# A change to a kernel

A Trainium2 kernel in Tile for eight cores. Each change is traced through the code before it is run; then its result is given, and at the end why.

## The inputs

From the reference program:

~~~python
kernel_name = 'mk_conv_preact_d1_conv_nchw256_r2_d849b3'
_drawn_inputs = setup_float32
def setup_float32(seed: int=0):
    np.random.seed(seed)
    _w = jnp.asarray
    def _rec_inputs():
        import jax
        import jax.numpy as jnp
        _gk = jax.random.key(0)
        x = -0.0002091 + 1 * jax.random.normal(jax.random.fold_in(_gk, 1), (32, 128, 56, 56), jnp.float32)
        return x
    x = _rec_inputs()
    def _L0_conv_setup():
        import jax, jax.numpy as jnp
        import numpy as np
        THRESHOLD = 0.05
        def _quantize(weight, Wp, Wn):
            max_val = jnp.max(jnp.abs(weight))
            safe_max = jnp.where(max_val > 0, max_val, jnp.ones_like(max_val))
            w_norm = jnp.where(max_val > 0, weight / safe_max, weight)
            delta = THRESHOLD * jnp.max(jnp.abs(w_norm))
            tern = jnp.where(w_norm > delta, 1.0, jnp.where(w_norm < -delta, -1.0, 0.0)).astype(weight.dtype)
            wq = jnp.where(tern > 0, Wp[0] * tern, jnp.where(tern < 0, Wn[0] * tern, tern))
            return wq
        key = jax.random.key(0)
        k1, k2, k3 = jax.random.split(key, 3)
        x = jax.random.normal(k1, (32, 128, 56, 56), dtype=jnp.float32)
        weight = jax.random.normal(k2, (128, 128, 3, 3), dtype=jnp.float32) * 0.05
        bias = jax.random.normal(k3, (128,), dtype=jnp.float32) * 0.01
        Wp = jnp.ones((1,), dtype=jnp.float32)
        Wn = jnp.ones((1,), dtype=jnp.float32)
        return {'x': x, 'weight': weight, 'bias': bias, 'Wp': Wp, 'Wn': Wn}
    _L0_conv_all = _L0_conv_setup()
    _L0_conv_in = {k: v for k, v in _L0_conv_all.items() if k in ('weight', 'bias', 'Wp', 'Wn')}
    del _L0_conv_all
    return {'x': x, 'L0_conv_weight': _L0_conv_in['weight'], 'L0_conv_bias': _L0_conv_in['bias'], 'L0_conv_Wp': _L0_conv_in['Wp'], 'L0_conv_Wn': _L0_conv_in['Wn']}
def setup_float32(seed=0):
    import zlib
    import numpy as np
    out = dict(_drawn_inputs(seed))
    spreads = {}
    factors = {'L0_conv_bias': 174.019}
    for name, (base, spread) in spreads.items():
        noise = np.random.default_rng([zlib.crc32(name.encode()), seed]).standard_normal(out[name].shape)
        drawn = base * np.exp(spread * noise) if base else spread * noise
        out[name] = jnp.asarray(drawn.astype(out[name].dtype))
    for name, factor in factors.items():
        out[name] = (out[name] * factor).astype(out[name].dtype)
    return out
def setup_inputs():
    return {k: jnp.asarray(v).astype(jnp.bfloat16) for k, v in setup_float32(0).items()}
~~~

## The kernel

This version passes the check below.

~~~python
import math
import numpy as np
import concourse.bass as bass
from concourse import mybir
from concourse.masks import make_identity
from concourse.libnrt import ArmIdentity, get_fabric
BF = mybir.dt.bfloat16
F32 = mybir.dt.float32
ACT = mybir.ActivationFunctionType
ALU = mybir.AluOpType
AX = mybir.AxisListType
ET = mybir.EngineType
N_CORES = 8
NS = 4
H = 56
HW = H * H
CH = 8 * H
NCH = HW // CH
PW = H + 2
EPS = 1e-5
THR = float(np.float32(0.05))
WH = 128 * 9 // 2
SW = 64
UNITS = [[(0, 5), (5, 5), (10, 6), (16, 6), (22, 6), (28, 7), (35, 7), (42, 7), (49, 7)]] + [[(8 * i, 8) for i in range(7)]] * 3
ROUNDS = [(0, r, n, 2 if r < 28 else 1) for r, n in UNITS[0]]
ROUNDS += [(1, r, n, 1) for r, n in UNITS[1]]
ROUNDS += [(2, r, n, 1) for r, n in ((0, 8), (8, 16), (24, 16), (40, 16))]
ROUNDS += [(3, r, n, 1) for r, n in ((0, 16), (16, 16), (32, 24))]
SLOT = [0, 1, 2, 0]
PART = [0, 0, 1, 1]
DUMMY_A, DUMMY_C = 20, 14
def input_shard_spec():
    return {"x": (("core_a", "core_b", "hbm"), None, None, None)}
_BY_LOGICAL = {}
def _chip(arm):
    if not _BY_LOGICAL:
        for k in range(128):
            a = ArmIdentity(k, n=128)
            _BY_LOGICAL[a.logical] = a.pa
    base = arm.logical - arm.logical % N_CORES
    return [_BY_LOGICAL[base + r] for r in range(N_CORES)]
def kernel(tc, ins, outs):
    nc = tc.nc
    x, w, bias = ins["x"], ins["L0_conv_weight"], ins["L0_conv_bias"]
    wp, wn = ins["L0_conv_Wp"], ins["L0_conv_Wn"]
    xv = x.rearrange("n c h w -> n c (h w)")
    ov = outs[0].rearrange("(r n) c h w -> n c r (h w)", n=NS)
    fabric = get_fabric()
    with tc.sbuf_pool(name="const", bufs=1) as cp, \
         tc.sbuf_pool(name="work", bufs=2) as wk, \
         tc.psum_pool(name="ps", bufs=5) as pp, \
         tc.psum_pool(name="ps1", bufs=1) as pt:
        xr = cp.tile([128, NS, HW], BF, name="xr")
        recv = cp.tile([128, 3, 7, HW], BF, name="recv")
        wraw = cp.tile([128, 128 * 9 + 2], BF, name="wraw")
        wq = cp.tile([128, 9, 128], BF, name="wq")
        wT = cp.tile([128, 9, 128], BF, name="wT")
        wb = cp.tile([128, 9, 128], BF, name="wb")
        wa = cp.tile([128, 9, 128], BF, name="wa")
        ident = cp.tile([128, 128], BF, name="ident")
        gm = cp.tile([128, 128], F32, name="gm")
        gmq = cp.tile([128, 128], F32, name="gmq")
        gmb = cp.tile([128, 128], BF, name="gmb")
        gmqb = cp.tile([128, 128], BF, name="gmqb")
        gsel = cp.tile([128, 32], F32, name="gsel")
        diag = cp.tile([128, 128], BF, name="diag")
        onesb = cp.tile([128, 128], BF, name="onesb")
        biasb = cp.tile([128, 1], BF, name="biasb")
        wpn = cp.tile([128, 2], BF, name="wpn")
        wpnf = cp.tile([128, 2], F32, name="wpnf")
        biasf = cp.tile([128, 1], F32, name="biasf")
        epst = cp.tile([128, 1], F32, name="epst")
        thr2 = cp.tile([128, 2], F32, name="thr2")
        junk = cp.tile([128, 7, CH], BF, name="junk")
        junkv = cp.tile([128, CH], BF, name="junkv")
        sq3 = cp.tile([128, CH], BF, name="sq3")
        sq6 = cp.tile([128, CH], BF, name="sq6")
        mx = cp.tile([128, 1], F32, name="mx")
        nm = cp.tile([128, 1], F32, name="nm")
        ex2 = cp.tile([128, 1], F32, name="ex2")
        mall = cp.tile([128, 1], F32, name="mall")
        dpn = cp.tile([128, 2], F32, name="dpn")
        asum = cp.tile([128, 6], F32, name="asum")
        xns = [cp.tile([128, PW * PW], BF, name=f"xn{i}") for i in range(2)]
        tpa = pt.tile([128, 3, 128], BF, name="tpa")
        tpb = pt.tile([128, 6, 128], BF, name="tpb")
        sm = pt.tile([128, 512], F32, name="sm")
        warm = pp.tile([128, 8, H], F32, name="cps")[:].rearrange("p a b -> p (a b)")[:, 0:128]
        xs, xq = (pp.tile([128, 8, H], F32, name="cps")[:].rearrange("p a b -> p (a b)")[:, 0:SW] for _ in range(2))
        def stats_chunk(st, j, i, c):
            nc.vector.bn_stats(out=st[:, i, :], in_=xr[:, j, c * CH:(c + 1) * CH])
        def chunk0(c):
            return xr[:, 0, c * CH:(c + 1) * CH]
        def square_act(c, o, hi=CH):
            nc.scalar.activation(out=junk[:, o, :hi], in_=chunk0(c)[:, :hi], func=ACT.Square, accum_out=asum[:, o:o + 1])
        def square_dve(c, o, lo):
            nc.vector.scalar_tensor_tensor(out=junkv[:, lo:], in0=chunk0(c)[:, lo:], scalar=1.0, in1=chunk0(c)[:, lo:],
                                           op0=ALU.mult, op1=ALU.mult, accum_out=asum[:, o:o + 1])
        def sum_pe(to, src, lhsT, lo=0, hi=CH // SW, first=False, last=False):
            for i in range(lo, hi):
                nc.tensor.matmul(to, lhsT=lhsT[:], rhs=src[:, i * SW:(i + 1) * SW], start=first and i == 0,
                                 stop=last and i == CH // SW - 1)
        def moments(mv, st, n):
            nc.vector.bn_aggr(out=mv, in_=st[:, :n, :].rearrange("p a b -> p (a b)"))
            nc.vector.scalar_tensor_tensor(out=mv[:, 1:2], in0=mv[:, 0:1], scalar=mv[:, 0:1], in1=mv[:, 1:2],
                                           op0=ALU.mult, op1=ALU.add)
        def coefs(gp):
            gs = wk.tile([128, 2], F32, name="gs")
            nc.vector.tensor_copy(gs[:], gp)
            ng = wk.tile([128, 4], F32, name="ng")
            nc.vector.scalar_tensor_tensor(out=ng[:, 0:1], in0=gs[:, 0:1], scalar=gs[:, 0:1], in1=gs[:, 1:2],
                                           op0=ALU.mult, op1=ALU.subtract)
            nc.scalar.activation(out=ng[:, 1:2], in_=ng[:, 0:1], func=ACT.Sqrt, bias=epst[:], scale=-1.0)
            nc.vector.reciprocal(out=ng[:, 2:3], in_=ng[:, 1:2])
            return gs, ng
        def nbias(gs, ng):
            nc.vector.scalar_tensor_tensor(out=ng[:, 3:4], in0=gs[:, 0:1], scalar=-1.0, in1=ng[:, 2:3],
                                           op0=ALU.mult, op1=ALU.mult)
        def xview(j):
            return xr[:, j, :].rearrange("p (h w) -> p h w", w=H)
        def pad(j):
            return xns[j % 2][:].rearrange("p (h w) -> p h w", w=PW)
        def norm_act(j, ng, a, b):
            nc.scalar.activation(out=pad(j)[:, 1 + a:1 + b, 1:57], in_=xview(j)[:, a:b, :], func=ACT.Identity,
                                 bias=ng[:, 3:4], scale=ng[:, 2:3])
        def conv(j, r, n):
            ps = pp.tile([128, 8, H], F32, name="cps")
            for k in range(9):
                kh, kw = divmod(k, 3)
                nc.tensor.matmul(ps[:, :n, :], lhsT=wq[:, k, :], rhs=pad(j)[:, r + kh:r + kh + n, kw:kw + H],
                                 start=(k == 0), stop=(k == 8))
            return ps
        def split_unit(r, n):
            m = (n + 1) // 2
            parts = [(r, r + m), (r + m, r + n)]
            banks = [pp.tile([128, 8, H], F32, name="cps")[:, :b - a, :] for a, b in parts]
            def tap(k, w, src, dr, dc):
                for (a, b), ps in zip(parts, banks):
                    nc.tensor.matmul(ps, lhsT=w, rhs=src[:, a + dr:b + dr, dc:dc + H], start=(k < 0), stop=(k == 8))
            tap(-1, ident[:], xview(0), 0, 0)
            def taps():
                for k in range(9):
                    tap(k, wq[:, k, :], pad(0), k // 3, k % 3)
                nc.scalar.activation(out=xview(0)[:, r:r + m, :], in_=banks[0], func=ACT.Identity, bias=biasf[:])
                return nc.vector.tensor_scalar(out=xview(0)[:, r + m:r + n, :], in0=banks[1], scalar1=biasf[:],
                                               scalar2=None, op0=ALU.add)
            return taps
        def evac(j, r, n, ps):
            xc = xr[:, j, r * H:(r + n) * H]
            return nc.vector.scalar_tensor_tensor(out=xc, in0=ps[:, :n, :].rearrange("p a b -> p (a b)"),
                                                  scalar=biasf[:], in1=xc, op0=ALU.add, op1=ALU.add)
        def load_last():
            q = HW // 4
            with tc.If(pid == 0) as root:
                nc.sync.dma_start(out=xr[:, 3, :], in_=xv[3, :, :])
            with root.Else():
                for i in range(4):
                    piece = nc.sync.dma_start(out=xr[:, 3, i * q:(i + 1) * q], in_=xv[3, :, i * q:(i + 1) * q])
                    tc.add_manual_dep(piece.ins, first_evacs[i].ins.name, mybir.DependencyInfo(
                        mybir.DependencyClass.Sync, mybir.DependencyReason.DATA), reason="send first")
        def dummy(n):
            for _ in range(n):
                nc.tensor.matmul(warm, lhsT=ident[:], rhs=ident[:], start=True, stop=True)
        with tc.manual_schedule(engines={ET.PE, ET.DVE, ET.Activation, ET.SP, ET.Pool}):
            def ld(eng, a, b):
                eng.dma_start(out=xr[:, 0, a * CH:b * CH], in_=xv[0, :, a * CH:b * CH])
            def col(v):
                return v.rearrange("(c o) -> c o", o=1)
            wf = w.rearrange("o i a b -> o (i a b)")
            nc.sync.dma_start(out=wraw[:, 0:WH], in_=wf[:, 0:WH])
            nc.scalar.dma_start(out=wraw[:, WH:2 * WH], in_=wf[:, WH:])
            ld(nc.sync, 0, 1)
            ld(nc.scalar, 1, 3)
            ld(nc.sync, 3, 5)
            nc.vector.memset(epst[:], EPS)
            nc.scalar.activation(out=dpn[:, 0:1], in_=epst[:], func=ACT.Sqrt)
            with nc.allow_non_contiguous_dma(reason="tiny parameter vectors"):
                nc.sync.dma_start(out=wpn[:, 1:2], in_=col(wn).to_broadcast([128, 1]))
                ld(nc.sync, 5, 7)
                nc.sync.dma_start(out=wpn[:, 0:1], in_=col(wp).to_broadcast([128, 1]))
                nc.sync.dma_start(out=xr[:, 1, :], in_=xv[1, :, :])
                nc.sync.dma_start(out=biasb[:], in_=col(bias))
            nc.sync.dma_start(out=xr[:, 2, :], in_=xv[2, :, :])
            pid = nc.sync.partition_id()
            nc.vector.memset(gsel[:], 0.25)
            nc.vector.memset(onesb[:], 1.0)
            nc.vector.memset(thr2[:, 0:1], THR)
            nc.vector.memset(thr2[:, 1:2], -THR)
            make_identity(nc, ident[:])
            nc.gpsimd.affine_select(out=gsel[:], in_=gsel[:], pattern=[[-4, 32]], compare_op=ALU.is_ge,
                                    fill=0.0, base=0, channel_multiplier=1)
            nc.gpsimd.affine_select(out=gsel[:], in_=gsel[:], pattern=[[4, 32]], compare_op=ALU.is_ge,
                                    fill=0.0, base=3, channel_multiplier=-1)
            gs4 = gsel[:].rearrange("p (g u) -> p g u", u=1).to_broadcast([128, 32, 4])
            def by_group(t):
                return t[:].rearrange("p (g u) -> p g u", u=4)
            nc.gpsimd.tensor_copy(out=by_group(gm), in_=gs4)
            nc.gpsimd.tensor_scalar(out=gmq[:], in0=gm[:], scalar1=float(HW), scalar2=0.0, op0=ALU.mult, op1=ALU.add)
            nc.gpsimd.tensor_copy(out=gmqb[:], in_=gmq[:])
            for t in xns:
                nc.vector.memset(t[:, 0:PW + 1], 0.0)
                nc.vector.memset(t[:, PW * PW - PW - 1:PW * PW], 0.0)
                edge = t[:, 2 * PW - 1:2 * PW - 1 + 56 * PW].rearrange("p (h w) -> p h w", w=PW)
                nc.vector.memset(edge[:, :, 0:2], 0.0)
            for _ in range(DUMMY_A):
                nc.tensor.matmul(warm, lhsT=onesb[:], rhs=onesb[:], start=True, stop=True)
            wv = wraw[:, 0:2 * WH].rearrange("o (i k) -> o i k", k=9)
            for k in range(9):
                nc.tensor.transpose(tpa[:, k, :] if k < 3 else tpb[:, k - 3, :], wv[:, :, k], ident[:])
            nc.vector.tensor_reduce(out=wraw[:, 2 * WH:2 * WH + 1], in_=wraw[:, 0:WH], axis=AX.X, op=ALU.max,
                                    apply_absolute_value=True)
            nc.vector.tensor_reduce(out=mx[:], in_=wraw[:, WH:2 * WH + 1], axis=AX.X, op=ALU.max,
                                    apply_absolute_value=True)
            nc.vector.tensor_copy(out=wT[:, 0:3, :], in_=tpa[:])
            nc.vector.tensor_scalar(out=diag[:], in0=ident[:], scalar1=mx[:], scalar2=None, op0=ALU.mult)
            nc.vector.tensor_copy(out=wT[:, 3:9, :], in_=tpb[:])
            nc.scalar.copy(by_group(gmb), gs4)
            square_act(0, 0)
            square_act(2, 1)
            square_act(1, 2)
            square_act(4, 3, 256)
            nc.scalar.copy(wpnf[:], wpn[:])
            square_act(5, 4)
            nc.gpsimd.tensor_tensor(out=sq3[:], in0=chunk0(3), in1=chunk0(3), op=ALU.mult)
            sum_pe(xs, chunk0(0), gmb, first=True)
            sum_pe(xs, chunk0(1), gmb, hi=2)
            nc.tensor.matmul(sm[:, 0:128], lhsT=onesb[:], rhs=diag[:], start=True, stop=True)
            sum_pe(xs, chunk0(1), gmb, lo=2)
            for c in range(2, 5):
                sum_pe(xs, chunk0(c), gmb)
            sum_pe(xs, chunk0(5), gmb)
            sum_pe(xs, chunk0(6), gmb, last=True)
            nc.vector.reduce_max(out=mall[:], in_=sm[:, 0:128], axis=AX.X)
            nc.vector.tensor_tensor(out=dpn[:], in0=mall[:].to_broadcast([128, 2]), in1=thr2[:], op=ALU.mult)
            square_dve(4, 5, 256)
            nc.vector.tensor_tensor(out=sq6[:], in0=chunk0(6), in1=chunk0(6), op=ALU.mult)
            sum_pe(xq, sq3, gmqb, first=True)
            sum_pe(xq, sq6, gmqb)
            nc.tensor.matmul(xq[:, 0:6], lhsT=gmq[:], rhs=asum[:], start=False, stop=True)
            nc.scalar.activation(out=junk[:, 5, 0:SW], in_=xs, func=ACT.Identity, scale=-1.0 / HW, accum_out=nm[:])
            nc.scalar.activation(out=junk[:, 6, 0:SW], in_=xq, func=ACT.Identity, scale=1.0 / (HW * HW), accum_out=ex2[:])
            taps = [split_unit(*t) for t in UNITS[0][:2]]
            dummy(DUMMY_C)
            def below(eng, src, a, b):
                eng.tensor_scalar(out=wb[:, a:b, :], in0=src[:, a:b, :], scalar1=dpn[:, 1:2],
                                  scalar2=wpnf[:, 1:2], op0=ALU.is_lt, op1=ALU.mult)
            def above(src, a, b):
                nc.vector.tensor_scalar(out=wa[:, a:b, :], in0=src[:, a:b, :], scalar1=dpn[:, 0:1],
                                        scalar2=wpnf[:, 0:1], op0=ALU.is_gt, op1=ALU.mult)
            def ternary(a, b):
                nc.vector.tensor_tensor(out=wq[:, a:b, :], in0=wa[:, a:b, :], in1=wb[:, a:b, :], op=ALU.subtract)
            below(nc.gpsimd, wT, 3, 6)
            below(nc.vector, wT, 0, 3)
            above(wT, 0, 9)
            ng = wk.tile([128, 4], F32, name="ng")
            nc.vector.scalar_tensor_tensor(out=ng[:, 0:1], in0=nm[:], scalar=nm[:], in1=epst[:], op0=ALU.mult,
                                           op1=ALU.subtract, reverse1=True)
            nc.scalar.activation(out=ng[:, 1:2], in_=ex2[:], func=ACT.Sqrt, bias=ng[:, 0:1])
            ternary(0, 3)
            below(nc.vector, wT, 6, 9)
            nc.vector.reciprocal(out=ng[:, 2:3], in_=ng[:, 1:2])
            nc.vector.tensor_scalar(out=pad(0)[:, 1:7, 1:57], in0=xview(0)[:, 0:6, :], scalar1=nm[:],
                                    scalar2=ng[:, 2:3], op0=ALU.add, op1=ALU.mult)
            nc.scalar.activation(out=ng[:, 3:4], in_=ng[:, 2:3], func=ACT.Identity, scale=nm[:])
            ternary(3, 6)
            ternary(6, 9)
            for a, b in [(6, 17)]:
                norm_act(0, ng, a, b)
            nc.scalar.copy(biasf[:], biasb[:])
            first_evacs = []
            for j in range(NS):
                if j == 2:
                    load_last()
                units = UNITS[j]
                todo = list(range(NCH))
                for u, (r, n) in enumerate(units):
                    if (j, u) == (0, 0):
                        done = taps[0]()
                        norm_act(0, ng, 17, 33)
                    elif (j, u) == (0, 1):
                        done = taps[1]()
                        norm_act(0, ng, 33, 49)
                        norm_act(0, ng, 49, 56)
                    else:
                        done = evac(j, r, n, conv(j, r, n))
                    if j == 0:
                        first_evacs.append(done)
                    if j + 1 == NS:
                        continue
                    if u == 0:
                        st = wk.tile([128, NCH, 6], F32, name="st")
                    if u >= len(units) - 7:
                        for c in todo[:2]:
                            stats_chunk(st, j + 1, c, c)
                        todo = todo[2:]
                    if u == len(units) - 4:
                        mv = wk.tile([128, 2], F32, name="mv")
                        moments(mv[:], st, NCH)
                    if u == len(units) - 3:
                        gp = sm[:, 138 + 2 * j:140 + 2 * j]
                        nc.tensor.matmul(gp, lhsT=gm[:], rhs=mv[:], start=True, stop=True)
                        gs, ng = coefs(gp)
                        nbias(gs, ng)
                        norm_act(j + 1, ng, 0, 28)
                        norm_act(j + 1, ng, 28, 56)
        groups = [list(range(N_CORES))]
        half = [(1, 4), (4, 8)]
        def px(r, n):
            return slice(r * H, (r + n) * H)
        for part in range(2):
            arrived, sent = (), ()
            rounds = [t for t in ROUNDS if PART[t[0]] == part]
            first = [sum(t[3] for t in rounds[:k]) for k in range(len(rounds))]
            used = sorted({SLOT[t[0]] for t in rounds})
            with tc.collective(replica_groups=groups, sems=sum(t[3] for t in rounds), stream=f"part{part}",
                               shared_outs=[recv[:, s, :, :] for s in used]) as cc:
                cc.wait_entry_barrier(synchronizes=[])
                for arm in tc.SwitchCoreId([ET.Pool], n=128):
                    rk = arm.logical % N_CORES
                    peers = _chip(arm)
                    root = peers[0]
                    masks = [fabric.get_dma_mask(p.rid, int(p.se_id), root.rid, int(root.se_id)) for p in peers]
                    for k, (j, r, n, ns) in enumerate(rounds):
                        if rk == 0:
                            for h, (lo, hi) in enumerate(half if ns == 2 else [(1, 8)]):
                                inc = sum(m.bit_count() for m in masks[lo:hi])
                                arrived += cc.wait_inc(cc.sems[first[k] + h], inc,
                                            acquire=[recv[:, SLOT[j], lo - 1:hi - 1, px(r, n)]]),
                        else:
                            h = 1 if ns == 2 and rk >= half[1][0] else 0
                            sent += cc.remote_dma(recv[:, SLOT[j], rk - 1, px(r, n)], xr[:, j, px(r, n)],
                                          remote_sem=cc.sems[first[k] + h], pid=root.pnc, routing_id=root.rid,
                                          dma_engine_mask=masks[rk]),
            def own(k):
                j, r, n, _ = rounds[k]
                nc.sync.dma_start(out=ov[j, :, 0, px(r, n)], in_=xr[:, j, px(r, n)])
            ahead = 2 if part == 0 else 0
            def put(k):
                j, r, n, ns = rounds[k]
                if k == 0:
                    own(0)
                if k < ahead:
                    own(k + 1)
                elif k > ahead:
                    own(k)
                for lo, hi in half if ns == 2 else [(1, 8)]:
                    nc.sync.dma_start(out=ov[j, :, lo:hi, px(r, n)], in_=recv[:, SLOT[j], lo - 1:hi - 1, px(r, n)])
            most = len(rounds) - part
            with tc.manual_schedule(engines={ET.SP}):
                with tc.If(pid == 0):
                    for k in range(most):
                        put(k)
                met = nc.sync.nop()
                for one in (arrived[:first[most]] if part else arrived) + sent:
                    tc.add_manual_dep(met.ins, one.ins.name, mybir.DependencyInfo(
                        mybir.DependencyClass.Sync, mybir.DependencyReason.DATA), reason="arrivals")
                if part:
                    with tc.If(pid == 0):
                        put(most)
~~~

## The check

Each version is built for the chip and then run in the instruction-level simulator with its race detector on. The run must end, and the outputs must be finite and agree with the reference within bounds. A version can fail by a data race, a semaphore race, a deadlock, NaN or inf, wrong values, a read of memory that it has not written, or a refusal by the build. The simulator fills memory that was never written with NaN and refuses most reads of bytes that still belong to an earlier tile. Tile gives a tile its slot at its first write; tiles of one tag take their slots in the order in which the code first writes them, while other ready work may be reordered; a deadlock over slots is found when the kernel is built.

## Change 1, to the kernel above

~~~diff
--- before.py
+++ after.py
@@ -20,6 +20,7 @@
 EPS = 1e-5
 THR = float(np.float32(0.05))
 WH = 128 * 9 // 2
+QP, QD = 512, 5 * CH + 368
 SW = 64
 UNITS = [[(0, 5), (5, 5), (10, 6), (16, 6), (22, 6), (28, 7), (35, 7), (42, 7), (49, 7)]] + [[(8 * i, 8) for i in range(7)]] * 3
 ROUNDS = [(0, r, n, 2 if r < 28 else 1) for r, n in UNITS[0]]
@@ -61,7 +62,6 @@
         gm = cp.tile([128, 128], F32, name="gm")
         gmq = cp.tile([128, 128], F32, name="gmq")
         gmb = cp.tile([128, 128], BF, name="gmb")
-        gmqb = cp.tile([128, 128], BF, name="gmqb")
         gsel = cp.tile([128, 32], F32, name="gsel")
         diag = cp.tile([128, 128], BF, name="diag")
         onesb = cp.tile([128, 128], BF, name="onesb")
@@ -72,9 +72,8 @@
         epst = cp.tile([128, 1], F32, name="epst")
         thr2 = cp.tile([128, 2], F32, name="thr2")
         junk = cp.tile([128, 7, CH], BF, name="junk")
-        junkv = cp.tile([128, CH], BF, name="junkv")
-        sq3 = cp.tile([128, CH], BF, name="sq3")
-        sq6 = cp.tile([128, CH], BF, name="sq6")
+        junkv = cp.tile([128, 2 * CH], BF, name="junkv")
+        psq = cp.tile([128, QP], F32, name="psq")
         mx = cp.tile([128, 1], F32, name="mx")
         nm = cp.tile([128, 1], F32, name="nm")
         ex2 = cp.tile([128, 1], F32, name="ex2")
@@ -91,11 +90,15 @@
             nc.vector.bn_stats(out=st[:, i, :], in_=xr[:, j, c * CH:(c + 1) * CH])
         def chunk0(c):
             return xr[:, 0, c * CH:(c + 1) * CH]
-        def square_act(c, o, hi=CH):
-            nc.scalar.activation(out=junk[:, o, :hi], in_=chunk0(c)[:, :hi], func=ACT.Square, accum_out=asum[:, o:o + 1])
-        def square_dve(c, o, lo):
-            nc.vector.scalar_tensor_tensor(out=junkv[:, lo:], in0=chunk0(c)[:, lo:], scalar=1.0, in1=chunk0(c)[:, lo:],
+        def square_act(a, b, o):
+            nc.scalar.activation(out=junk[:, o, :b - a], in_=xr[:, 0, a:b], func=ACT.Square, accum_out=asum[:, o:o + 1])
+        def square_dve(a, b, o):
+            nc.vector.scalar_tensor_tensor(out=junkv[:, :b - a], in0=xr[:, 0, a:b], scalar=1.0, in1=xr[:, 0, a:b],
                                            op0=ALU.mult, op1=ALU.mult, accum_out=asum[:, o:o + 1])
+        def square_pool(a, b):
+            n = (b - a) // 2
+            nc.gpsimd.tensor_tensor(out=psq[:], in0=xr[:, 0, a:b], in1=xr[:, 0, a:b], op=ALU.mult)
+            nc.gpsimd.tensor_tensor(out=psq[:, 0:n], in0=psq[:, 0:n], in1=psq[:, n:2 * n], op=ALU.add)
         def sum_pe(to, src, lhsT, lo=0, hi=CH // SW, first=False, last=False):
             for i in range(lo, hi):
                 nc.tensor.matmul(to, lhsT=lhsT[:], rhs=src[:, i * SW:(i + 1) * SW], start=first and i == 0,
@@ -110,6 +113,7 @@
             ng = wk.tile([128, 4], F32, name="ng")
             nc.vector.scalar_tensor_tensor(out=ng[:, 0:1], in0=gs[:, 0:1], scalar=gs[:, 0:1], in1=gs[:, 1:2],
                                            op0=ALU.mult, op1=ALU.subtract)
+            nc.vector.tensor_scalar(out=ng[:, 0:1], in0=ng[:, 0:1], scalar1=0.0, scalar2=None, op0=ALU.min)
             nc.scalar.activation(out=ng[:, 1:2], in_=ng[:, 0:1], func=ACT.Sqrt, bias=epst[:], scale=-1.0)
             nc.vector.reciprocal(out=ng[:, 2:3], in_=ng[:, 1:2])
             return gs, ng
@@ -196,7 +200,6 @@
                 return t[:].rearrange("p (g u) -> p g u", u=4)
             nc.gpsimd.tensor_copy(out=by_group(gm), in_=gs4)
             nc.gpsimd.tensor_scalar(out=gmq[:], in0=gm[:], scalar1=float(HW), scalar2=0.0, op0=ALU.mult, op1=ALU.add)
-            nc.gpsimd.tensor_copy(out=gmqb[:], in_=gmq[:])
             for t in xns:
                 nc.vector.memset(t[:, 0:PW + 1], 0.0)
                 nc.vector.memset(t[:, PW * PW - PW - 1:PW * PW], 0.0)
@@ -215,13 +218,13 @@
             nc.vector.tensor_scalar(out=diag[:], in0=ident[:], scalar1=mx[:], scalar2=None, op0=ALU.mult)
             nc.vector.tensor_copy(out=wT[:, 3:9, :], in_=tpb[:])
             nc.scalar.copy(by_group(gmb), gs4)
-            square_act(0, 0)
-            square_act(2, 1)
-            square_act(1, 2)
-            square_act(4, 3, 256)
+            square_act(0, CH, 0)
+            square_act(CH + QP, 3 * CH, 1)
+            square_act(3 * CH, 4 * CH, 2)
+            square_act(4 * CH, 5 * CH, 3)
             nc.scalar.copy(wpnf[:], wpn[:])
-            square_act(5, 4)
-            nc.gpsimd.tensor_tensor(out=sq3[:], in0=chunk0(3), in1=chunk0(3), op=ALU.mult)
+            square_act(5 * CH, QD, 4)
+            square_pool(CH, CH + QP)
             sum_pe(xs, chunk0(0), gmb, first=True)
             sum_pe(xs, chunk0(1), gmb, hi=2)
             nc.tensor.matmul(sm[:, 0:128], lhsT=onesb[:], rhs=diag[:], start=True, stop=True)
@@ -232,10 +235,8 @@
             sum_pe(xs, chunk0(6), gmb, last=True)
             nc.vector.reduce_max(out=mall[:], in_=sm[:, 0:128], axis=AX.X)
             nc.vector.tensor_tensor(out=dpn[:], in0=mall[:].to_broadcast([128, 2]), in1=thr2[:], op=ALU.mult)
-            square_dve(4, 5, 256)
-            nc.vector.tensor_tensor(out=sq6[:], in0=chunk0(6), in1=chunk0(6), op=ALU.mult)
-            sum_pe(xq, sq3, gmqb, first=True)
-            sum_pe(xq, sq6, gmqb)
+            for i in range(QP // 2 // SW):
+                nc.tensor.matmul(xq, lhsT=gmq[:], rhs=psq[:, i * SW:(i + 1) * SW], start=(i == 0), stop=False)
             nc.tensor.matmul(xq[:, 0:6], lhsT=gmq[:], rhs=asum[:], start=False, stop=True)
             nc.scalar.activation(out=junk[:, 5, 0:SW], in_=xs, func=ACT.Identity, scale=-1.0 / HW, accum_out=nm[:])
             nc.scalar.activation(out=junk[:, 6, 0:SW], in_=xq, func=ACT.Identity, scale=1.0 / (HW * HW), accum_out=ex2[:])
@@ -251,6 +252,7 @@
                 nc.vector.tensor_tensor(out=wq[:, a:b, :], in0=wa[:, a:b, :], in1=wb[:, a:b, :], op=ALU.subtract)
             below(nc.gpsimd, wT, 3, 6)
             below(nc.vector, wT, 0, 3)
+            square_dve(QD, HW, 5)
             above(wT, 0, 9)
             ng = wk.tile([128, 4], F32, name="ng")
             nc.vector.scalar_tensor_tensor(out=ng[:, 0:1], in0=nm[:], scalar=nm[:], in1=epst[:], op0=ALU.mult,
~~~

### Trace

1. The hunks in order:
 - New constants `QP, QD = 512, 5 * CH + 368`. With `CH` = 448, `QD` = 2608.
 - `gmqb`, `sq3` and `sq6` are dropped. `junkv` grows to `[128, 896]` BF, and `psq` `[128, 512]` F32 is added.
 - `square_act` and `square_dve` now take pixel ranges, and `square_pool` is new. They touch `junk`, `junkv`, `psq` and columns of `asum`.
 - `coefs` gains an in-place `ALU.min` with 0.0 on `ng[:, 0:1]`.
 - The Pool copy into `gmqb` goes.
 - The five ACT squares get new ranges, and Pool's square of chunk 3 becomes `square_pool(CH, CH + QP)`.
 - `square_dve(4, 5, 256)`, the `sq6` product and the two `sum_pe(xq, ...)` calls go. Four fp32 matmuls of `psq` into `xq` replace them.
 - `square_dve(QD, HW, 5)` is inserted after `below(nc.vector, wT, 0, 3)`.

2. Space. Removed per partition: `gmqb` 256, `sq3` 896, `sq6` 896, together 2048 bytes. Added: 896 in `junkv` and 2048 in `psq`, together 2944. Growth is 896 bytes. The large tiles are `recv` 131712, `xr` 25088, the `xns` pair 13456, the four weight tiles 9216 and `junk` 6272. With the small ones the sum is near 190 to 195 thousand bytes, against about 212992 usable by the Trainium skill's SBUF page. The margin is far above 5 KiB.

3. Does any use of a removed name survive? `gmqb` was read only as `lhsT` in the two removed `sum_pe(xq, ...)` calls; `sq3` and `sq6` only there and in their producers. All of these go. `gmq` is still written by Pool's `tensor_scalar` from `gm`, and both the new matmuls and the old `asum` matmul read it.

4. Do the ranges cover image 0 exactly once? ACT takes [0, 448) to column 0, [960, 1344) to 1, [1344, 1792) to 2, [1792, 2240) to 3 and [2240, 2608) to 4. Pool takes [448, 960). DVE takes [2608, 3136) to column 5. The lengths 448 + 384 + 448 + 448 + 368 + 512 + 528 add up to 3136, which is `HW`. The widest ACT output is 448, inside a `junk` row; the DVE output of 528 fits 896. The arithmetic covers every pixel.

5. `square_pool`: `n` = 256. The first `tensor_tensor` writes all of `psq[:, 0:512]` from BF inputs. The second adds `psq[:, 256:512]` to `psq[:, 0:256]` in place, element on element. Could Pool's second instruction see stale bytes of another core? Each element stays on its own partition, and core k owns the same 16 partitions in both instructions, so the cross-core hazard does not arise; Tile also tracks the RAW on `psq`. Operands are SBUF only, so the bar on PSUM for Pool does not apply.

6. The accumulation into `xq`. `QP // 2 // SW` = 4. Trip i=0 reads `psq[:, 0:64]` with `start=True`, i=1 reads 64:128, and i=3 reads 192:256 with `stop=False`. Every trip writes all 64 columns of `xq`. Then `nc.tensor.matmul(xq[:, 0:6], lhsT=gmq[:], rhs=asum[:], start=False, stop=True)` adds to columns 0 to 5. The bits are set by then, so it accumulates. `lhsT` and `rhs` are both F32. `xq` has its own `cps` bank, so another group's start does not clear its bits.

7. Who writes `asum[:, 0:6]` before that matmul reads it? The matmul takes `rhs=asum[:]`, all six columns. Before it in the code, the writers are `square_act(..., 0)` to `square_act(..., 4)`, each with `accum_out=asum[:, o:o + 1]`: columns 0 to 4. No memset of `asum` is printed anywhere. The removed `square_dve(4, 5, 256)` was the write of column 5, and it stood before the matmul.

8. Could the inserted `square_dve(QD, HW, 5)` still feed it? It stands after `taps = [split_unit(...)]`, `dummy(DUMMY_C)` and two `below` calls, hence after the `asum` matmul in trace order. Tile builds dependencies from access history: a read met first and a write met later form a WAR edge, so the DVE write waits for the matmul and not the reverse. PE and DVE are both in the `manual_schedule` list, so each issues in the written order and nothing moves the producer up within DVE's queue either. The matmul waits only for ACT's five columns, and column 5 holds never-written bytes at its read. That is met on every schedule.

9. What follows? Column 5 is filled with NaN in the simulator. `matmul` contracts over 128 partitions, so `xq[:, 5]` turns NaN. The `accum_out=ex2[:]` sum over 64 columns takes it in, then `Sqrt`, `reciprocal`, `ng[:, 2:3]` and all of image 0's normalisation. The origin is the unwritten read; NaN would be its consequence.

10. Does the moved line make a cycle? DVE's queue reaches `square_dve` after `below(nc.vector, wT, 0, 3)` and waits for the `asum` matmul. That matmul needs ACT's squares, Pool's `psq` and earlier PE work; PE's matmul with `diag` needs DVE work issued earlier. The `below` ops need `dpn` and `wpnf`, also earlier. No wait points back, so no hang.

11. The clamp in `coefs`: `ng[:, 0:1]` is written by the `scalar_tensor_tensor` just before and holds mean² − E[x²]. `min` with 0 makes the `Sqrt` argument `-ng + eps` at least 1e-5. The same-engine dependency is through `ng`, which Tile tracks. Harmless.

12. Weighing. Ranges, space, accumulation flags and engine legality close. The certain fault is column 5 of `asum`, read by the PE before its only writer. It is met early, before any convolution, and depends on no timing; because the write is ordered after the read by a WAR edge, it is not a race. The forecast is a failure by a read of memory never written, with NaN as the spread of it.

Verdict before the run: it reads memory that it has not written, or goes out of bounds (chance of passing: 3 in 100).

### Result

The version read memory that it had not written, or went out of bounds.

~~~text
concourse.bass_interp.WorkerFailure: Worker process crashed during simulation: 1 (exit code 1), 2 (exit code 1), 3 (exit code 1), 4 (exit code 1), 5 (exit code 1), 6 (exit code 1), 7 (exit code 1), 8 (exit code 1)
Worker 1 raised RuntimeError: Attempt to read data for sbuf tensor asum_134 (id: 34) accessed memory that's partially uninitialized
(The other workers' errors are in this exception's `raised`, and on stderr.)
~~~

## Trying a fix

Step 7 found this fault and step 8 fixed its order: `asum_134` in the message is `asum`, whose column 5 the PE reads before `square_dve(QD, HW, 5)`. The repair must put that write ahead of the matmul, keeping its new range.

~~~diff
--- before.py
+++ after.py
@@ -236,4 +236,5 @@
             nc.vector.reduce_max(out=mall[:], in_=sm[:, 0:128], axis=AX.X)
             nc.vector.tensor_tensor(out=dpn[:], in0=mall[:].to_broadcast([128, 2]), in1=thr2[:], op=ALU.mult)
+            square_dve(QD, HW, 5)
             for i in range(QP // 2 // SW):
                 nc.tensor.matmul(xq, lhsT=gmq[:], rhs=psq[:, i * SW:(i + 1) * SW], start=(i == 0), stop=False)
@@ -253,5 +254,4 @@
             below(nc.gpsimd, wT, 3, 6)
             below(nc.vector, wT, 0, 3)
-            square_dve(QD, HW, 5)
             above(wT, 0, 9)
             ng = wk.tile([128, 4], F32, name="ng")
~~~

All six columns of `asum` are now written before the matmul in the code, so its read waits for the DVE write. The place is that of the old `square_dve`; DVE there waits only for loads and for the earlier `diag` matmul, so no cycle arises. No tile or byte is added. The ranges sum to 3136 and the products stay fp32. What remains is a second fault hidden behind the first, in the `psq` path or the clamp; none is visible. Chance of passing: 93 in 100.

The patched version passed the check.

The run confirms that the sixth column's write now precedes its read; the patched version was not run on a chip. It cures the fault and gives up the change's later place: `below(nc.vector, wT, 0, 3)` on DVE queues behind the 528-pixel square. Ahead of `reduce_max` would also serve. "DVE there waits only for loads and for the earlier `diag` matmul" is false: its queue also waits for PE's transposes and for the writes of `ident` by `make_identity`.

## Why change 1 failed

Tile takes dependencies from the order in which the code issues accesses, so a write that stands below a read is held behind it and cannot feed it. This rule comes from the code's order and Tile's access tracking, and the refusal from the checker. Before the change, `square_dve(4, 5, 256)` stood above the read.

A chip would be harmed (not run): the matmul would take whatever bytes column 5 held, and image 0's second moment would lack 528 pixels per channel.

The trace in hindsight. The forecast of the trace was right. Steps 7 and 8 decided it, and both hold; the patched version passed once that order was put right. No NaN was reported: the checker stopped at the read, so the spread in step 9 was not run. The counts in step 4 add up to 3136 and step 2's growth to 896 bytes; step 2's total is only an estimate. Step 1 overstates one point that does not bear on the verdict: `square_act(0, CH, 0)` keeps chunk 0's old range, so four of the five ACT squares change range.

To carry over. When a change moves one producer of a column-wise accumulator tile, find the read of the whole tile and check that every column's writer still stands before it in the code, because Tile orders a later write behind the read.
